# A change to a kernel

A Trainium2 kernel in raw Bass. Each change is traced through the code before it is run; then its result is given, and at the end why.

## The inputs

From the reference program:

~~~python
kernel_name = 'mk_adaln_d1_jaxref_r8_271a69'
~~~

The reference program's inputs, by name, type and shape:

~~~text
L0_attn_y_all: float32 [1, 2048, 128]
L0_attn_Wq: float32 [128, 128]
L0_attn_bq: float32 [128]
L0_attn_Wk: float32 [128, 128]
L0_attn_bk: float32 [128]
L0_attn_Wv: float32 [128, 128]
L0_attn_bv: float32 [128]
L0_attn_Wo: float32 [128, 128]
L0_attn_bo: float32 [128]
L0_ffn_w_router: float32 [128, 16]
L0_ffn_b_router: float32 [16]
L0_ffn_w1: float32 [512, 128]
L0_ffn_b1: float32 [512]
L0_ffn_w2: float32 [128, 512]
L0_ffn_b2: float32 [128]
L0_c: float32 [1, 128]
L0_wmod: float32 [128, 768]
~~~

## The kernel

This version passes the check below. Parts that the changes do not touch are left out, as marked.

~~~python
from contextlib import ExitStack
import concourse.bass as bass
from concourse import mybir
ALU = mybir.AluOpType
ACT = mybir.ActivationFunctionType
AX = mybir.AxisListType
F32 = mybir.dt.float32
F32R = mybir.dt.float32r
BF16 = mybir.dt.bfloat16
P = 128
GT = 4
GW = GT * P
# ... lines 13 to 19 stand in the diff
VECTOR_SPLITS = ()
SCALAR_NORMS = (2, 3, 4, 5, 6, 7)
VECTOR_HALVES = ()
HIDES_FROM = 1
ONE_TURNS = (1, 2, 3)
SWUNG = (0, 1, 2)
UNDER = -87.33
# ... lines 27 to 56 stand in the diff
    _, T, D = x_in.shape
    HID = w1_in.shape[0]
    NBLK = wr_in.shape[1]
# ... lines 60 to 62 left out
    NG = T // GW
    NH = HID // P
    PADS = 8 - TOPK
    KEYS = NBLK + PADS
    PER = P // NBLK
    QSCALE = float(D) ** -0.5
    assert D == P and wq_in.shape[1] == P and HID == GW and NG == 4
# ... lines 70 to 94 left out
    def run(plan, steps):
        for word in plan.split():
            steps[word[0]](int(word[1:]))
    with ExitStack() as ctx:
        def sb(name, shape, dt=F32):
            return ctx.enter_context(nc.sbuf_tensor(name, shape, dt))
        def sem(name):
            return ctx.enter_context(nc.semaphore(name))
        bank = [ctx.enter_context(nc.psum_tensor(f"bank{i}", [P, GW], F32)) for i in range(8)]
        score_bank = bank[0:3]
        turn_bank = bank[3:5]
        ctx_bank, norm_bank, proj_bank = bank[5], bank[6], bank[7]
# ... lines 107 to 110 left out
        zt_hi, zt_lo = sb("zt_hi", [P, T], F32R), sb("zt_lo", [P, T], F32R)
# ... lines 112 to 114 left out
        p_full = sb("p_full", [P, 2, GW])
        p_hi, p_lo = sb("p_hi", [P, RING, GW], F32R), sb("p_lo", [P, RING, GW], F32R)
        ctx_sb = sb("ctx_sb", [P, GW])
        hid_full = sb("hid_full", [P, 2, GW])
        hid_hi, hid_lo = sb("hid_hi", [P, NH, GW], F32R), sb("hid_lo", [P, NH, GW], F32R)
        y_sb = sb("y_sb", [P, 2, GW])
        res = sb("res", [P, 2, GW])
# ... lines 122 to 129 stand in the diff
        ga_wide, ga_row = sb("ga_wide", [P, P]), sb("ga_row", [P, P])
        gbb2_wide, gbb2_row = sb("gbb2_wide", [P, P]), sb("gbb2_row", [P, P])
        x_due, hid_last = sb("x_due", [P, 2, P]), sb("hid_last", [P, NH, GW // 2])
        back = sb("back", [P, P + 1])
        w1 = sb("w1", [P, NH, P])
        w1_t = sb("w1_t", [P, HID])
        w2, w2_gated = sb("w2", [P, HID]), sb("w2_gated", [P, HID])
        w1t_hi, w1t_lo = sb("w1t_hi", [P, HID], F32R), sb("w1t_lo", [P, HID], F32R)
        w1_full, w2_full = sb("w1_full", [P, HID]), sb("w2_full", [P, HID])
        w2t_hi, w2t_lo = sb("w2t_hi", [P, HID], F32R), sb("w2t_lo", [P, HID], F32R)
        wr = sb("wr", [P, NBLK])
# ... lines 141 to 150 stand in the diff
        gate, half_sign = sb("gate", [P, 6]), sb("half_sign", [P, 2])
        gbb2 = sb("gbb2", [P, 1])
        ident = sb("ident", [P, P])
        ident_b = sb("ident_b", [P, P], BF16)
# ... lines 155 to 161 stand in the diff
        rstd = sb("rstd", [P, 2, NT])
        neg_mean = sb("neg_mean", [P, 2, NT])
        mean_rstd = sb("mean_rstd", [P, 2, NT])
        cmax = sb("cmax", [P, NT, NG])
        nmax = sb("nmax", [P, NG, 2 * P])
        rden = sb("rden", [P, NT])
        shut_by_tensor = (NG - 1,)
        shut, spread = sb("shut", [P, GW], BF16), sb("spread", [P, P], BF16)
# ... lines 170 to 174 left out
        top8 = sb("top8", [P, GT, 8])
        marked = sb("marked", [P, GT, KEYS])
        chosen = sb("chosen", [P, GT, NBLK, PER], BF16)
# ... lines 178 to 185 stand in the diff
        pads_made = sem("pads_made")
# ... lines 187 to 197 stand in the diff
            sem(n) for n in ("w2_turned", "w2_hi_s", "w2_lo_s", "wr_mm", "wr_full_s", "wr_s"))
        stats, power_s = sem("stats"), sem("power_s")
        xn_by_act, xn_by_dve = sem("xn_by_act"), sem("xn_by_dve")
        nmax_s, score_hid = sem("nmax_s"), sem("score_hid")
        dve_step, pool_step = sem("dve_step"), sem("pool_step")
        xt_mm, nt_hi_s, nt_lo_s, z_tok_s = sem("xt_mm"), sem("nt_hi_s"), sem("nt_lo_s"), sem("z_tok_s")
        q_mm, q_hi_s, q_lo_s = sem("q_mm"), sem("q_hi_s"), sem("q_lo_s")
        turn_mm, turn_out, first_max_mm, first_max = (sem(n) for n in ("turn_mm", "turn_out", "first_max_mm", "first_max"))
        scored, p_hi_s, p_full_s, p_bank_s = sem("scored"), sem("p_hi_s"), sem("p_full_s"), sem("p_bank_s")
        p_lo_pool, p_lo_dve, pv_done = sem("p_lo_pool"), sem("p_lo_dve"), sem("pv_done")
        ctx_out = sem("ctx_out")
        logits_mm, keys_s, chosen_s, chosen_turned, keep_s = (
            sem(n) for n in ("logits_mm", "keys_s", "chosen_s", "chosen_turned", "keep_s"))
        hid_hi_s, hid_lo_dve, hid_lo_pool = (sem(n) for n in ("hid_hi_s", "hid_lo_dve", "hid_lo_pool"))
        y_mm, y_out, y_turned, res_s = (sem(n) for n in ("y_mm", "y_out", "y_turned", "res_s"))
        w2_gated_s, gbb2_mm, gbb2_row_s, x_due_s = (sem(n) for n in ("w2_gated_s", "gbb2_mm", "gbb2_row_s", "x_due_s"))
        hid_last_s, row_mm, row_res_s = sem("hid_last_s"), sem("row_mm"), sem("row_res_s")
        x_tiles = x_in.rearrange("b (g i p) d -> g p (b i) d", p=P, i=GT)
        out_tiles = out.rearrange("b (g i p) d -> g p (b i) d", p=P, i=GT)
        row = lambda v: v.rearrange("(o n) -> o n", o=1)
        def grp(a, g):
            return a[:, g * GW:(g + 1) * GW]
        def tile(a, n):
            return a[:, n * P:(n + 1) * P]
# ... lines 222 to 225 left out
        def norm_rows(n):
            return xn1[:, n] if n < NG else xn2[:, n % 2]
        def norm_half(n, first, second):
            return grp(first if n < NG else second, n % NG)
        def norm_applied(n):
            if n == 0:
                return first_applied, GT
            by_act = scalar_applies(n)
            return xn_by_act if by_act else xn_by_dve, sum(scalar_applies(k) == by_act for k in range(1, n + 1))
# ... lines 235 to 264 left out
        value_cols = norm_bank[:, 0:P]
        back_cols, gate_cols = (norm_bank[:, k * P:(k + 1) * P] for k in (0, 1))
        up_bank, down_bank, router_cols = ctx_bank, ctx_bank, ctx_bank[:, 0:NBLK]
        def first_bank(i):
            return (norm_bank, turn_bank[1])[i]
# ... lines 270 to 286 left out
        def _(sp):
            def load(dst, src, done):
                sp.dma_start(dst, src).then_inc(done, 16)
            def load_column(n, src, done):
                load(cols[:, n:n + 1], src.rearrange("(p o) -> p o", o=1), done)
            def load_x(g):
                load(tokens(x, g), x_tiles[g], x_in_s[g])
            def load_bias(n, src, done):
                load(bias_pad[0:1, n, :], row(src), done)
            for i in range(2):
                load(x[:, 2 * i:2 * i + 2, :], x_tiles[0][:, 2 * i:2 * i + 2, :], x_in_s[0] if i else x_first_s)
            load(wk[:], wk_in, wk_in_s)
            sp.wait_ge(pads_made, 1)
            load_bias(BQ, bq_in, bias_qk_in_s)
            load_bias(BK, bk_in, bias_qk_in_s)
            load_x(1)
            load(wmod[:, 2 * D:], wmod_in[:, 2 * D:], mod2_in_s)
            load(w1[:], w1_in.rearrange("(p m) d -> p m d", p=P), w1_in_s)
            load(wv[:], wv_in, wv_in_s)
# ... lines 306 to 313 stand in the diff
            load(wr[:], wr_in, wr_in_s)
            load(br_row[:], row(br_in), wr_in_s)
            for n in range(NG):
# ... lines 317 to 324 left out
        def _(pool):
# ... lines 326 to 329 left out
            def step(ins):
                ahead(ins)
                pool.wait_ge(pool_step, steps[0])
# ... lines 333 to 349 left out
            def token_halves(g):
                pool.wait_ge(*norm_applied(g))
# ... lines 352 to 354 left out
            def gates():
# ... lines 356 to 360 left out
                pool.tensor_scalar(ga_wide[:], ident[:], 0.0, gate[:, GA:GA + 1], ALU.mult, ALU.add).then_inc(gate_s, 1)
                pool.wait_ge(b2_in_s, 16)
                step(pool.tensor_scalar(gbb2[:], gate[:, GB:GB + 1], cols[:, B2:B2 + 1], None, ALU.mult))
                pool.tensor_scalar(gbb2_wide[:], ident[:], 0.0, gbb2[:], ALU.mult, ALU.add).then_inc(gate_s, 1)
            def prepare(i):
                if i == 0:
                    pool.memset(pow_half[:], -0.5)
                    step(pool.memset(ident[:], 0.0))
                    pool.affine_select(out=ident[:], in_=ident[:], compare_op=ALU.not_equal, fill=1.0, base=0,
                                       pattern=[[-1, P]], channel_multiplier=1).then_inc(ident_made, 1)
                elif i == 6:
                    pool.wait_ge(mod_out, 1)
                    gates()
                elif i == 1:
# ... lines 375 to 383 stand in the diff
                    step(pool.memset(unseen[:], 0.0))
                    pool.affine_select(out=unseen[:], in_=unseen[:], compare_op=ALU.is_ge, fill=FAR, base=0,
                                       pattern=[[1, P]], channel_multiplier=-1).then_inc(unseen_made, 1)
# ... lines 387 to 389 left out
                elif i == 11:
                    pool.wait_ge(wr_full_s, 1)
                    pool.wait_ge(wr_in_s, 32)
                    step(pool.tensor_tensor(wr_full[0:1, :], wr_full[0:1, :], br_row[:], ALU.add))
                    step(pool.tensor_copy(wr_halves[:, 0, :], wr_full[:]))
# ... lines 395 to 399 left out
                elif i == 12:
                    pool.wait_ge(gbb2_row_s, 1)
                    pool.wait_ge(*emptied(f"o{NG - 1}", 1))
# ... lines 403 to 408 stand in the diff
                    step(pool.affine_select(out=spread_full[:], in_=spread_full[:], compare_op=ALU.is_ge, fill=0.0, base=0,
                                            pattern=[[1, P]], channel_multiplier=-PER))
                    step(pool.affine_select(out=spread_full[:], in_=spread_full[:], compare_op=ALU.is_ge, fill=0.0,
                                            base=PER - 1, pattern=[[-1, P]], channel_multiplier=PER))
# ... lines 413 to 423 left out
            run(GPSIMD_PLAN, {"z": prepare, "j": first_half_power, "p": power, "u": token_halves, "l": split, "k": hidden_low})
        @block.scalar
        def _(act):
            act.dma_start(cols[:, C:C + 1], c_in.rearrange("o p -> p o")).then_inc(c_in_s, 16)
            act.dma_start(wmod[:, 0:2 * D], wmod_in[:, 0:2 * D]).then_inc(mod1_in_s, 16)
            act.dma_start(wq[:], wq_in).then_inc(wq_in_s, 16)
            act.wait_ge(warm_made, 1)
            nc.scalar.activation(warm[:, 1:2], warm[:, 0:1], ACT.Exp)
# ... lines 432 to 449 stand in the diff
                elif i == 6:
                    act.wait_ge(w1_turned, 1)
                    nc.scalar.copy(w1_t[:], up_bank[:]).then_inc(w1_t_s, 1)
                elif i == 11:
                    act.wait_ge(mod_out, 1)
                    act.wait_ge(base_made, 1)
                    nc.scalar.activation(lift2[:, 1:], base[:, 1:], ACT.Identity, scale=one_cb[:])
                    nc.scalar.copy(lift2[:, 0:1], mod[:, SB_:SB_ + 1]).then_inc(lift_s, 1)
                elif i == 12:
                    act.wait_ge(wr_mm, 1)
                    nc.scalar.copy(wr_full[:], router_cols).then_inc(wr_full_s, 1)
                elif i == 9:
                    act.wait_ge(w1_mm, 1)
                    nc.scalar.copy(w1_full[:], up_bank[:]).then_inc(w1_full_s, 1)
                elif i == 7:
                    act.wait_ge(w1_bias_s, 1)
                    nc.scalar.copy(w1t_hi[:], w1_full[:]).then_inc(w1_hi_s, 1)
                elif i == 13:
                    act.wait_ge(w2_in_s, 16)
                    act.wait_ge(gate_s, 1)
                    nc.scalar.activation(w2_gated[:], w2[:], ACT.Identity, scale=gate[:, GB:GB + 1]).then_inc(w2_gated_s, 1)
                elif i == 14:
                    act.wait_ge(gbb2_mm, 1)
                    nc.scalar.copy(gbb2_row[:], proj_bank[:, 0:P]).then_inc(gbb2_row_s, 1)
                elif i == 15:
                    store_row(act, 0)
                elif i == 8:
                    act.wait_ge(w2_turned, 1)
                    nc.scalar.copy(w2_full[:], down_bank[:])
                    nc.scalar.copy(w2t_hi[:], down_bank[:]).then_inc(w2_hi_s, 1)
            def apply(n):
                k = n // NG
                act.wait_ge(power_s, n + 1)
                if n == 0 or n == NG:
                    act.wait_ge(ones_made, n // NG + 1)
                elif n >= NG + 2:
                    act.wait_ge(xt_mm, n - 1)
                for i in range(GT):
                    t = n % NG * GT + i
                    last = nc.scalar.activation(norm_rows(n)[:, i, 1:], x[:, t, 1:], ACT.Identity,
                                                bias=mean_rstd[:, k, t:t + 1], scale=rstd[:, k, t:t + 1])
                last.then_inc(xn_by_act, 1)
            def first_high(i):
                half = slice(i * GW // 2, (i + 1) * GW // 2)
                act.wait_ge(xt_mm if i else first_turned, 1)
                nc.scalar.copy(zt_hi[:, half], first_bank(i)[:, 0:GW // 2]).then_inc(nt_hi_s if i else first_hi, 1)
            def norm_high(n):
                act.wait_ge(xt_mm, n + 1)
                nc.scalar.copy(norm_half(n, zt_hi, h_hi), norm_bank[:]).then_inc(nt_hi_s, 1)
            def q_high(g):
                act.wait_ge(q_mm, g + 1)
                nc.scalar.copy(grp(g_hi, g), proj_bank[:]).then_inc(q_hi_s, 1)
            def exps(t):
# ... lines 503 to 510 left out
                if whole(t):
                    nc.scalar.activation(p_last[:], src, ACT.Exp).then_inc(p_hi_s, 1)
                    return
                nc.scalar.activation(p_hi[:, s, w:], src, ACT.Exp).then_inc(p_hi_s, 1)
                if vector_splits(t):
                    nc.scalar.activation(src, src, ACT.Exp).then_inc(p_bank_s, 1)
                else:
# ... lines 518 to 520 left out
                    nc.scalar.activation(p_full[:, n % 2, w:], src, ACT.Exp).then_inc(p_full_s, 1)
            def ctx_copy(g):
# ... lines 523 to 525 left out
                nc.scalar.copy(ctx_sb[:], ctx_bank[:]).then_inc(ctx_out, 1)
            def keep_copy(g):
                act.wait_ge(chosen_turned, g + 1)
                if g in shut_by_tensor:
                    nc.scalar.copy(shut[:], norm_bank[:, 0:GW // 2].bitcast(BF16)).then_inc(keep_s, 1)
                else:
# ... lines 532 to 535 left out
                    nc.scalar.copy(keeps, chose).then_inc(keep_s, 1)
            def hidden(n):
# ... lines 538 to 541 left out
                if by_tensor:
                    half = GW // 2
                    nc.scalar.activation(hid_hi[:, n % NH, 0:half], turned_bank(f"h{n}")[:, 0:half], ACT.Relu).then_inc(hid_hi_s, 1)
                    nc.scalar.activation(hid_last[:, n % NH, :], turned_bank(f"h{n}")[:, half:], ACT.Relu).then_inc(hid_last_s, 1)
                    return
                nc.scalar.copy(hid_hi[:, n % NH, :], hid_full[:, n % 2, :]).then_inc(hid_hi_s, 1)
            def y_copy(n):
                g, part = n, result_part(n)
                act.wait_ge(y_mm, NH * (n + 1))
                if n == 0:
                    act.wait_ge(gate_s, 2)
                elif n >= 2:
                    act.wait_ge(y_turned, g - 1)
                nc.scalar.activation(y_sb[:, g % 2, part], y_bank(n)[:, part], ACT.Identity, bias=gbb2[:]).then_inc(y_out, 1)
# ... lines 556 to 558 left out
        def _(dve):
            steps = [0]
            def step(ins):
                steps[0] += 1
                ins.then_inc(dve_step, 1)
                dve.wait_ge(dve_step, steps[0])
# ... lines 565 to 585 left out
            def first_apply(i):
                dve.wait_ge(power_s if i else first_power, 1)
                if i == 0:
                    dve.wait_ge(ones_made, 1)
                for t in (2 * i, 2 * i + 1):
                    nc.vector.tensor_scalar(norm_rows(0)[:, t, 1:], x[:, t, 1:], mv[:, 0, t, 0:1],
                                            rstd[:, 0, t:t + 1], ALU.subtract, ALU.mult).then_inc(first_applied, 1)
# ... lines 593 to 599 left out
            def first_low(i):
                half = slice(i * GW // 2, (i + 1) * GW // 2)
                dve.wait_ge(nt_hi_s if i else first_hi, 1)
                last = nc.vector.tensor_tensor(zt_lo[:, half], first_bank(i)[:, 0:GW // 2], zt_hi[:, half].bitcast(F32),
                                               ALU.subtract)
                if i:
                    last.then_inc(nt_lo_s, 1)
            def norm_low(n):
                dve.wait_ge(nt_hi_s, n + 1)
                nc.vector.tensor_tensor(norm_half(n, zt_lo, h_lo), norm_bank[:],
                                        norm_half(n, zt_hi, h_hi).bitcast(F32), ALU.subtract).then_inc(nt_lo_s, 1)
            def q_low(g):
                dve.wait_ge(q_hi_s, g + 1)
                nc.vector.tensor_tensor(grp(g_lo, g), proj_bank[:], grp(g_hi, g).bitcast(F32),
                                        ALU.subtract).then_inc(q_lo_s, 1)
            def row_max(k):
# ... lines 616 to 618 left out
                if g == 0:
                    dve.wait_ge(first_max_mm, r + 1)
                    if r == 0:
                        dve.wait_ge(ones_made, 2)
# ... lines 623 to 638 left out
            def shift(g):
                dve.wait_ge(*filled(f"b{g}"))
                dve.wait_ge(q_lo_s, g + 1)
# ... lines 642 to 648 left out
            def hide(t):
# ... lines 650 to 654 left out
                nc.vector.tensor_tensor(later, later, unseen[:], ALU.add).then_inc(score_hid, 1)
# ... lines 656 to 660 left out
            def attention_out(g):
                for half in range(2):
                    src = turned_bank(f"o{g}", half)[:].rearrange("p (i d) -> p i d", i=2)
                    t = g * GT + 2 * half
                    dve.wait_ge(*filled(f"o{g}", half))
# ... lines 666 to 706 left out
            def hidden(n):
# ... lines 708 to 713 left out
                nc.vector.scalar_tensor_tensor(out=hid_full[:, n % 2, :], in0=turned_bank(f"h{n}")[:], scalar=0.0,
                                               in1=grp(keep, g), op0=ALU.max, op1=ALU.mult).then_inc(turn_out, 1)
# ... lines 716 to 727 left out
            def finish(n):
                g, part = n, result_part(n)
                if g >= 2:
                    dve.wait_ge(stored[g - 2], 16)
                dve.wait_ge(y_turned, n + 1)
# ... lines 733 to 749 stand in the diff
                                                   in1=fold_hi[:].bitcast(F32), op0=ALU.mult,
                                                   op1=ALU.subtract).then_inc(fold_lo_s, 1)
                elif i == 5:
                    dve.wait_ge(ga_row_s, 1)
                    nc.vector.tensor_tensor(back[:, 0:P], back_cols, ga_row[:], ALU.mult).then_inc(back_s, 1)
                elif i == 6:
                    dve.wait_ge(w1_full_s, 1)
                    dve.wait_ge(b1_in_s, 16)
# ... lines 758 to 766 stand in the diff
                    dve.wait_ge(x_due_s, 1)
                    dve.wait_ge(stored[NG - 3], 16)
                dve.wait_ge(row_mm, i + 1)
                nc.vector.tensor_tensor(res[:, (NG - 1) % 2, t * P:(t + 1) * P], row_bank(i)[:, 0:P], x_due[:, i, :],
                                        ALU.add).then_inc(row_res_s, 1)
            nc.vector.memset(filler[:], 0.0).then_inc(filler_made, 1)
            nc.vector.memset(warm[:, 0:1], 0.0).then_inc(warm_made, 1)
            nc.vector.memset(xn1[:, :, :, 0:1], 1.0).then_inc(ones_made, 1)
            step(nc.vector.memset(back[:, P:P + 1], 0.0))
            nc.vector.memset(back[0:1, P:P + 1], 1.0)
# ... lines 777 to 788 stand in the diff
        def _(pe):
            mm = nc.tensor.matmul
            def three(dst, w_hi, w_lo, m_hi, m_lo, hi_wait=None, lo_wait=None, start=True, stop=True):
                if hi_wait:
                    pe.wait_ge(*hi_wait)
                mm(dst, w_hi, m_hi, start=start, stop=False)
                mm(dst, w_lo, m_hi, start=False, stop=False)
                if lo_wait:
                    pe.wait_ge(*lo_wait)
                return mm(dst, w_hi, m_lo, start=False, stop=stop)
            def turn_free(word, k=0):
                n = turn_of[word] + k
                if n >= 2:
                    pe.wait_ge(turn_out, n - 1)
# ... lines 803 to 814 stand in the diff
                    elif n == 2:
                        pe.wait_ge(back_s, 1)
                elif n == NG:
                    pe.wait_ge(nt_lo_s, NG)
                    pe.wait_ge(ones_made, 2)
# ... lines 820 to 837 stand in the diff
                g, r, c = chunk_of[k]
                w = chunk_width(g, r, c)
                if g > 0:
                    dst = turned_bank(f"a{k}")
# ... lines 842 to 849 stand in the diff
                last = mm(dst[:, 0:w], tile(g_hi, g * GT + r), zt_hi[:, c * GW:c * GW + w], start=True, stop=not masked)
                if masked:
                    if k == 0:
                        pe.wait_ge(causal_made, 1)
                        pe.wait_ge(copies_made, 1)
                    last = mm(dst[:, w - P:w], ident_b[:], causal[:], start=False, stop=True)
                last.then_inc(turn_mm if g > 0 else first_max_mm, 1)
            def turn_max(g):
                dst = turned_bank(f"b{g}")
# ... lines 859 to 863 left out
                if one_turn(g):
                    last = nc.tensor.transpose(tile(dst, 0), nmax[:, g, 0:P], ident[:])
                else:
                    for r in range(GT):
                        last = nc.tensor.transpose(tile(dst, r), nmax[:, g, Q * r:Q * r + P], ident[:])
                last.then_inc(turn_mm, 1)
            def first_passes(t):
                g, j = tile_of[t]
                w = from_col[t]
                dst = score_bank[t % SCORE_BANKS]
# ... lines 874 to 882 stand in the diff
                if j == 0:
                    pe.wait_ge(q_hi_s, g + 1)
                    pe.wait_ge(nt_lo_s, g + 1)
                high = g_hi[:, g * GW + w:(g + 1) * GW]
                mm(dst[:, w:], tile(zt_hi, j), high, start=True, stop=False)
                mm(dst[:, w:], tile(zt_lo, j), high, start=False, stop=False)
            def score(t):
                g, j = tile_of[t]
                w = from_col[t]
                dst = score_bank[t % SCORE_BANKS]
                if t not in SCORED_AHEAD:
                    first_passes(t)
                if j == 0:
                    pe.wait_ge(q_lo_s, g + 1)
# ... lines 897 to 902 left out
            def weigh(t):
# ... lines 904 to 913 left out
                if whole(t):
                    pe.wait_ge(p_hi_s, t + 1)
                    mm(ctx_bank[:, w:], norm_rows(g)[:, GT - 1, :], p_last[:], start=False, stop=True).then_inc(pv_done, 1)
                    return
                three(ctx_bank[:, w:], z_hi[:, j, :], z_lo[:, j, :], p_hi[:, s, w:], p_lo[:, s, w:],
                      (p_hi_s, t + 1), split_done(t), start=(j == 0), stop=(j == GT * (g + 1) - 1)).then_inc(pv_done, 1)
# ... lines 920 to 926 stand in the diff
                    turn_free(f"o{g}", half)
                    for i in range(2):
                        last = mm(dst[:, 2 * i * P:2 * i * P + P + 1], tile(ctx_sb, 2 * half + i), back[:],
                                  start=True, stop=True)
                    last.then_inc(turn_mm, 1)
            def router(g):
                halves = wr_halves[:].rearrange("p s e -> p (s e)")
                if g in SWUNG:
                    pe.wait_ge(nt_hi_s, NG + g + 1)
                    pe.wait_ge(nt_lo_s, NG + g + 1)
# ... lines 937 to 939 left out
                    mm(norm_bank[0:Q, :], halves, grp(h_lo, g), start=False, stop=True).then_inc(logits_mm, 1)
                    return
                sums = [sums_bank(g)[:, i * 2 * NBLK:(i + 1) * 2 * NBLK] for i in range(GT)]
                if g == NG - 1:
                    pe.wait_ge(*score_free(TILES - 1))
                    pe.wait_ge(nt_hi_s, NG + g + 1)
                else:
                    pe.wait_ge(nt_lo_s, NG + g + 1)
                for i in range(GT):
                    mm(sums[i], tile(h_hi, g * GT + i), halves, start=(i == 0), stop=False)
                pe.wait_ge(nt_lo_s, NG + g + 1)
# ... lines 951 to 966 left out
            def hidden(n):
                g, m = n // NH, n % NH
                dst = turned_bank(f"h{n}")
# ... lines 970 to 977 left out
                if m == 0:
                    pe.wait_ge(nt_lo_s, NG + g + 1)
# ... lines 980 to 982 left out
            def shut_channels(n):
                pe.wait_ge(keep_s, n // NH + 1)
                mm(turned_bank(f"h{n}")[:], spread[:], shut[:], start=False, stop=True).then_inc(turn_mm, 1)
# ... lines 986 to 991 left out
            def down(n):
                k, m = n // NH, n % NH
                g, part = k, result_part(k)
                if m == 0:
                    if k == 0:
                        pe.wait_ge(w2_lo_s, 1)
                        pe.wait_ge(q_lo_s, NG)
# ... lines 999 to 1006 left out
            def turn_y(n):
# ... lines 1008 to 1015 left out
                for i in range(part.start // P, part.stop // P):
                    last = nc.tensor.transpose(tile(result_bank(n), i), tile(y_sb[:, g % 2], i), ident[:])
                last.then_inc(y_turned, 1)
            def prepare(i):
# ... lines 1020 to 1030 stand in the diff
                    pe.wait_ge(wk_in_s, 16)
                    mm(score_bank[2][:, 0:P], wk[:], lift1[:], start=False, stop=True).then_inc(wqk_mm, 1)
                elif i == 10:
                    pe.wait_ge(ident_made, 1)
                    pe.wait_ge(bias_qk_in_s, 32)
                    mm(score_bank[1][:, 0:P], bias_pad[:, BQ, :], ident[:], start=True, stop=False)
                    mm(score_bank[2][:, 0:P], bias_pad[:, BK, :], ident[:], start=True, stop=False)
                elif i == 2:
                    pe.wait_ge(wqk_t_s, 2)
# ... lines 1040 to 1063 stand in the diff
                    for m in range(NH):
                        last = nc.tensor.transpose(tile(up_bank, m), w1[:, m, :], ident[:])
# ... lines 1066 to 1072 stand in the diff
                    pe.wait_ge(wr_full_s, 1)
                    for m in range(NH):
                        last = nc.tensor.transpose(tile(down_bank, m), dealt(w2_gated[:])[:, m], ident[:])
                    last.then_inc(w2_turned, 1)
# ... lines 1077 to 1094 stand in the diff
        'L0_attn_Wo', 'L0_attn_bo', 'L0_ffn_w_router', 'L0_ffn_b_router', 'L0_ffn_w1', 'L0_ffn_b1', 'L0_ffn_w2',
        'L0_ffn_b2', 'L0_c', 'L0_wmod']
_OUTS = [((1, 2048, 128), 'float32')]
# ... lines 1098 to 1115 left out
~~~

## The check

Each version is built for the chip and then run in the instruction-level simulator with its race detector on. The run must end, and the outputs must be finite and agree with the reference within bounds. A version can fail by a data race, a semaphore race, a deadlock, NaN or inf, wrong values, a read of memory that it has not written, or a refusal by the build. The simulator fills memory that was never written with NaN and refuses most reads of bytes that still belong to an earlier tile. The race detector takes semaphore waits and drains, with what follows from them, as order. Queue order serves between TensorE's matmuls and transposes, except in the row-tile case below; on another engine it does not order a compute instruction's write after an earlier compute instruction's read, whatever the distance. It also counts as data races, when nothing orders them, two engines on one PSUM bank and 32-partition quadrant, reads included; two matmuls from different row tiles of one tiling mode into one bank and quadrant; and two Pool instructions in which different Q7 cores both read or both write the same 16 partitions, the cores being counted from each operand's start partition. A wait on an engine's compute instruction covers its earlier compute instructions. Most reads of SBUF or PSUM bytes last written under another tensor's name are refused, padding included.

## Change 1, to the kernel above

~~~diff
--- before.py
+++ after.py
@@ -13,7 +13,7 @@
 EPS = 1e-5
 FAR = -1e30
 FURTHEST = 3e38
-WAKE = 8
+WAKE = 32
 Q = 32
 RING = 6
 SCORE_BANKS = 3
@@ -27,30 +27,30 @@
 SCORED_AHEAD = (0, 1, 2, 4, 5, 6)
 FIRST_MAXES = ("a0", "a1", "a2", "a3")
 TENSOR_PLAN = """
-i1 i0 i3 z0 i2 z10 z1 n0 z2 z6 z3 q0 z4 z7 a0 a1 a2 a3 n1 p2 p1 p0 b0 q1 s0 s1 a4 a5 z5 s2 a6 s3 a7 n2 w0 a8 a9
-w1 w2 w3 a10 a11 p4 z9 p6 z8 b1 q2 o0 n3 s4 a12 p5 a13 s5 s6 a14 s7 a15 a16 w4 s8 a17 w5 a18 s9 a19 q3 a20 s10
-a21 w6 a22 s11 a23 w7 a24 w8 b2 w9 a25 w10 s12 a26 s13 a27 s14 w11 s15 a28 a29 w12 s16 o1 s17 s18 s19 a30 a31
-s20 w13 s21 a32 w14 a33 s22 a34 w15 a35 s23 w16 a36 a37 w17 w18 a38 a39 n4 w19 w20 b3 w21 r0 w22 s24 s25 h0 z11
-s26 w23 s27 s28 m0 s29 w24 n5 o2 s30 s31 h1 s32 r1 w25 w26 w27 h2 s33 w28 s34 w29 m1 w30 h3 n6 s35 s36 s37 r2
-s38 w31 w32 w33 h4 w34 w35 w36 s39 m2 w37 w38 w39 h5 d0 o3 d1 d2 d3 h6 h7 d4 h8 d5 h9 d6 n7 d7 h10 r3 d8 h11 d9
-d10 m3 y0 h12 v12 h13 v13 y1 d11 h14 v14 h15 v15 d12 d13 y2 d14 d15 t0 y3 t1
+z0 z10 z1 f0 f1 z2 z6 q0 z4 z3 a0 a1 a2 a3 n1 p1 z7 b0 p0 q1 s0 p2 z5 a4 a5 s1 s2 s3 a6 n2 a7 w0 a8 a9 w1 w2
+w3 a10 a11 p4 z9 p6 z8 b1 q2 o0 s4 n3 a12 p5 a13 s5 s6 a14 s7 a15 a16 w4 s8 a17 s9 a18 w5 a19 q3 a20 s10 a21
+w6 a22 s11 a23 w7 a24 w8 b2 w9 w10 a25 s12 a26 w11 s13 s14 a27 a28 s15 a29 s16 o1 s17 s18 a30 w12 a31 w13 s19
+a32 w14 a33 s20 a34 s21 s22 a35 w15 a36 w16 a37 w17 a38 n4 w18 a39 w19 s23 w20 b3 r0 w21 s24 s25 s26 w22 w23
+s27 s28 o2 m0 w24 s29 w25 s30 s31 n5 h0 w26 s32 w27 s33 r1 w28 s34 s35 w29 h1 s36 s37 z11 m1 w30 w31 n6 h2 h3
+s38 w32 w33 s39 r2 d0 h4 w34 w35 w36 w37 w38 w39 h5 d1 o3 d2 d3 h6 m2 h7 d4 h8 d5 h9 d6 n7 h10 d7 r3 h11 d8
+h12 d9 y0 m3 h13 y1 v12 v13 d10 d11 h14 v14 h15 v15 d12 y2 d13 d14 d15 t0 y3 t1
 """
 SCALAR_PLAN = """
-z0 z1 j0 j1 z3 z6 z11 q0 z4 n1 z9 a2 q1 e0 z5 e1 e2 n2 e3 c0 z13 z12 a3 z8 q2 e4 n3 e5 e6 e7 e8 q3 e9 e10 e11
-e12 e13 c1 e14 e15 e16 z7 e17 e18 e19 e20 a4 e21 n4 e22 e23 a5 e24 e25 e26 c2 m0 e27 e28 e29 n5 e30 h0 e31 e32
-a6 h1 e33 m1 e34 n6 e35 e36 e37 z14 h2 h3 e38 e39 c3 h4 m2 h5 y0 h6 h7 a7 h8 n7 h9 y1 h10 m3 h11 h12 h13 y2 h14
-h15 y3 z15
+z0 z2 j0 z1 z3 j1 q0 z6 z4 z11 n1 a2 z9 q1 e0 z5 e1 e2 e3 n2 z13 c0 z12 a3 q2 z8 e4 n3 e5 e6 e7 e8 e9 q3 e10
+e11 e12 e13 c1 e14 e15 e16 e17 e18 e19 z7 a4 e20 n4 e21 a5 e22 e23 e24 e25 c2 e26 e27 e28 m0 e29 e30 n5 e31
+e32 h0 e33 e34 a6 z14 m1 e35 h1 e36 n6 h2 e37 e38 e39 h3 c3 h4 h5 y0 m2 h6 h7 a7 h8 n7 y1 h9 h10 h11 m3 h12
+h13 y2 h14 h15 y3 z15
 """
 VECTOR_PLAN = """
-j0 z0 j1 a0 z1 a1 g1 z3 u0 u1 z10 g2 v1 s0 s1 s2 s3 q0 n1 b0 g3 s4 s5 z5 s6 s7 q1 s8 s9 s10 s11 n2 b1 x0 s12 s13
-s14 q2 s15 s16 n3 s17 i8 s18 s19 i9 s20 s21 i10 s22 s23 s24 i11 b2 s25 z6 s26 s27 q3 s28 s29 g4 x1 g5 s30 i20
-s31 s32 s33 s34 s35 i21 s36 s37 i22 s38 s39 n4 i23 b3 m0 c0 h0 x2 n5 g6 h1 m1 c1 n6 i36 h2 h3 i37 m2 i38 c2 i39
-h4 h5 x3 g7 h6 h7 h8 h9 n7 h10 m3 c3 h11 f0 k12 k13 f1 k14 k15 f2 f3 t0 t1
+j0 j1 z1 a0 a1 z2 g1 u0 z3 u1 g2 v1 z10 s0 s1 s2 s3 q0 n1 b0 g3 q1 s4 z5 s5 s6 s7 s8 s9 s10 s11 n2 b1 x0 s12
+s13 s14 q2 s15 s16 n3 s17 s18 i8 s19 i9 s20 s21 i10 s22 s23 s24 i11 b2 s25 s26 g4 s27 s28 s29 x1 z6 s30 g5 s31
+s32 s33 s34 s35 s36 i20 i21 q3 s37 s38 n4 s39 i22 i23 b3 m0 c0 x2 h0 n5 g6 m1 c1 i36 i37 h1 h2 n6 h3 i38 m2
+i39 c2 h4 h5 x3 g7 h6 h7 h8 h9 n7 h10 m3 c3 h11 k12 k13 f0 f1 k14 k15 f2 f3 t0 t1
 """
 GPSIMD_PLAN = """
-z0 z1 z4 j0 j1 u0 p1 z7 p2 z6 z8 l0 l1 l2 p3 u1 z11 u2 l4 l5 l6 l7 l8 l9 z10 l10 l12 l13 l14 l15 l16 l17 l18 p4
-l19 l20 l21 p5 l22 z9 u3 l24 l25 l26 l27 l28 l29 l30 p6 l31 k0 l32 l33 k1 l34 l35 l36 k2 l37 l38 k3 k4 k5 p7 k6
-k7 k8 k9 k10 k11 z12
+z0 z1 z7 z8 j0 j1 p1 p2 z6 u0 l0 l1 l2 p3 z13 z4 u1 l4 l5 z10 l6 l7 l8 l9 l10 z11 u2 l12 l13 l14 l15 l16 l17
+p4 l18 p5 l19 l20 l21 z9 l22 u3 l24 l25 l26 l27 l28 l29 l30 l31 l32 p6 k0 l33 l34 k1 l35 k2 l36 l37 l38 k3 k4
+k5 p7 k6 k7 k8 k9 z12 k10 k11
 """
 def adaln_attention_sparse_ffn(nc, x_in, wq_in, bq_in, wk_in, bk_in, wv_in, bv_in, wo_in, bo_in,
                                wr_in, br_in, w1_in, b1_in, w2_in, b2_in, c_in, wmod_in, out):
@@ -122,8 +122,9 @@
         future, unseen = sb("future", [P, GW]), sb("unseen", [P, P])
         wq, wk, wv, wo = (sb(n, [P, P]) for n in ("wq", "wk", "wv", "wo"))
         wq_t, wk_t, wv_t = (sb(n, [P, P]) for n in ("wq_t", "wk_t", "wv_t"))
-        bias_pad = sb("bias_pad", [P, 4, P])
+        bias_pad = sb("bias_pad", [P, 2, P])
         b1_row, br_row = sb("b1_row", [1, HID]), sb("br_row", [1, NBLK])
+        bo_row, bo_gated = sb("bo_row", [1, P]), sb("bo_gated", [1, P])
         base = sb("base", [P, P])
         lift1, lift2 = sb("lift1", [P, P]), sb("lift2", [P, P])
         fold_hi, fold_lo = sb("fold_hi", [P, P], F32R), sb("fold_lo", [P, P], F32R)
@@ -141,10 +142,10 @@
         wr_full = sb("wr_full", [P, NBLK])
         wr_halves = sb("wr_halves", [P, 2, NBLK], F32R)
         wmod = sb("wmod", [P, 6 * D])
-        cols = sb("cols", [P, 2])
-        C, B2 = range(2)
-        BQ, BK, BV, BO = range(4)
-        silu = sb("silu", [P, 4])
+        cols = sb("cols", [P, 3])
+        C, B2, BV = range(3)
+        BQ, BK = range(2)
+        silu = sb("silu", [P, 3])
         mod, one_cb = sb("mod", [P, 6]), sb("one_cb", [P, 1])
         SA, CA, GA, GB, SB_, CB = range(6)
         MOD_TILE = (0, 1, 2, 5, 3, 4)
@@ -155,7 +156,7 @@
         causal_full, causal = sb("causal_full", [P, P]), sb("causal", [P, P], BF16)
         pow_half = sb("pow_half", [P, GT])
         warm = sb("warm", [P, 2])
-        filler = sb("filler", [P, GW], BF16)
+        filler = sb("filler", [P, P], BF16)
         keep = sb("keep", [P, T], BF16)
         st = sb("st", [P, 2, NT, 6])
         mv = sb("mv", [P, 2, NT, 2])
@@ -178,8 +179,8 @@
         x_in_s = [sem(f"x_loaded{g}") for g in range(NG)]
         c_in_s, mod1_in_s, mod2_in_s, wq_in_s, wk_in_s, wv_in_s, wo_in_s = (
             sem(n) for n in ("c_loaded", "wmod1_loaded", "wmod2_loaded", "wq_loaded", "wk_loaded", "wv_loaded", "wo_loaded"))
-        bias_qk_in_s, bias_vo_in_s, w1_in_s, b1_in_s, w2_in_s, wr_in_s, b2_in_s = (
-            sem(n) for n in ("bias_qk_loaded", "bias_vo_loaded", "w1_loaded", "b1_loaded", "w2_loaded", "router_loaded", "b2_loaded"))
+        bias_qk_in_s, bv_in_s, bo_in_s, w1_in_s, b1_in_s, w2_in_s, wr_in_s, b2_in_s = (
+            sem(n) for n in ("bias_qk_loaded", "bv_loaded", "bo_loaded", "w1_loaded", "b1_loaded", "w2_loaded", "router_loaded", "b2_loaded"))
         x_first_s, first_applied = sem("x_first_loaded"), sem("first_applied")
         first_stats, first_power, first_turned, first_hi = (
             sem(n) for n in ("first_stats", "first_power", "first_turned", "first_hi"))
@@ -187,11 +188,12 @@
         stored = [sem(f"stored{g}") for g in range(NG)]
         ident_made, copies_made, causal_made, future_made, unseen_made, warm_made, filler_made, base_made, ones_made, keys_made, spread_made = (
             sem(n) for n in ("ident_made", "copies_made", "causal_made", "future_made", "unseen_made", "warm_made", "filler_made", "base_made", "ones_made", "keys_made", "spread_made"))
-        exp_c_s, silu_s, mod_mm, mod_out, lift_s, gate_s = (
-            sem(n) for n in ("exp_c_s", "silu_s", "mod_mm", "mod_out", "lift_s", "gate_s"))
+        tanh_c_s, silu_s, mod_mm, mod_out, lift_s, gate_s = (
+            sem(n) for n in ("tanh_c_s", "silu_s", "mod_mm", "mod_out", "lift_s", "gate_s"))
         wqk_mm, wqk_t_s, fold_mm, fold_hi_s, fold_lo_s = (
             sem(n) for n in ("wqk_mm", "wqk_t_s", "fold_mm", "fold_hi_s", "fold_lo_s"))
-        wv_mm, wv_t_s, back_mm, ga_row_s, back_s = (sem(n) for n in ("wv_mm", "wv_t_s", "back_mm", "ga_row_s", "back_s"))
+        wv_mm, wv_t_s, back_mm, ga_row_s, back_s, back_bias_s = (
+            sem(n) for n in ("wv_mm", "wv_t_s", "back_mm", "ga_row_s", "back_s", "back_bias_s"))
         w1_turned, w1_t_s, w1_mm, w1_full_s, w1_bias_s, w1_hi_s, w1_lo_s = (
             sem(n) for n in ("w1_turned", "w1_t_s", "w1_mm", "w1_full_s", "w1_bias_s", "w1_hi_s", "w1_lo_s"))
         w2_turned, w2_hi_s, w2_lo_s, wr_mm, wr_full_s, wr_s = (
@@ -306,8 +308,8 @@
             load_x(2)
             load(w2[:], w2_in, w2_in_s)
             load(wo[:], wo_in, wo_in_s)
-            load_bias(BV, bv_in, bias_vo_in_s)
-            load_bias(BO, bo_in, bias_vo_in_s)
+            load_column(BV, bv_in, bv_in_s)
+            load(bo_row[:], row(bo_in), bo_in_s)
             load_column(B2, b2_in, b2_in_s)
             load_x(3)
             load(b1_row[:], row(b1_in), b1_in_s)
@@ -375,9 +377,10 @@
                     step(pool.memset(causal_full[:], 0.0))
                     step(pool.affine_select(out=causal_full[:], in_=causal_full[:], compare_op=ALU.is_ge, fill=FAR, base=0,
                                             pattern=[[-1, P]], channel_multiplier=1))
+                    pool.tensor_copy(ident_b[:], ident[:]).then_inc(copies_made, 1)
                     pool.tensor_copy(causal[:], causal_full[:]).then_inc(causal_made, 1)
                 elif i == 7:
-                    step(pool.memset(future[:, GW - P:], 0.0))
+                    step(pool.memset(future[:], 0.0))
                     pool.affine_select(out=future[:, GW - P:], in_=future[:, GW - P:], compare_op=ALU.is_ge, fill=FAR, base=0,
                                        pattern=[[-1, P]], channel_multiplier=1).then_inc(future_made, 1)
                 elif i == 8:
@@ -403,6 +406,12 @@
                     for i in range(2):
                         last = pool.tensor_tensor(x_due[:, i, :], x[:, NT - 2 + i, :], gbb2_row[:], ALU.add)
                     last.then_inc(x_due_s, 1)
+                elif i == 13:
+                    pool.wait_ge(ga_row_s, 1)
+                    pool.wait_ge(bo_in_s, 16)
+                    step(pool.tensor_tensor(bo_gated[:], bo_row[:], ga_row[0:1, :], ALU.mult))
+                    pool.wait_ge(back_s, 1)
+                    pool.tensor_tensor(back[0:1, 0:P], back[0:1, 0:P], bo_gated[:], ALU.add).then_inc(back_bias_s, 1)
                 elif i == 4:
                     ahead(pool.memset(unchosen[:, :, NBLK:], 0.0))
                     step(pool.memset(spread_full[:], FAR))
@@ -432,18 +441,25 @@
             def prepare(i):
                 if i == 0:
                     act.wait_ge(c_in_s, 16)
-                    nc.scalar.activation(silu[:, 0:1], cols[:, C:C + 1], ACT.Exp, scale=-1.0).then_inc(exp_c_s, 1)
+                    nc.scalar.activation(silu[:, 0:1], cols[:, C:C + 1], ACT.Identity, scale=0.5)
+                    nc.scalar.activation(silu[:, 1:2], cols[:, C:C + 1], ACT.Tanh, scale=0.5).then_inc(tanh_c_s, 1)
+                    act.wait_ge(tanh_c_s, 1)
+                    nc.scalar.activation(silu[:, 2:3], silu[:, 1:2], ACT.Identity, scale=silu[:, 0:1],
+                                         bias=silu[:, 0:1]).then_inc(silu_s, 1)
+                elif i == 2:
+                    act.wait_ge(mod_mm, 2)
+                    nc.scalar.copy(lift1[:, 0:1], proj_bank[:, SA:SA + 1]).then_inc(lift_s, 1)
                 elif i == 1:
                     act.wait_ge(wqk_mm, 1)
                     nc.scalar.copy(wq_t[:], score_bank[1][:, 0:P]).then_inc(wqk_t_s, 1)
-                    act.wait_ge(wqk_mm, 2)
-                    nc.scalar.copy(wk_t[:], score_bank[2][:, 0:P]).then_inc(wqk_t_s, 1)
                 elif i == 3:
                     act.wait_ge(fold_mm, 1)
                     nc.scalar.activation(fold_hi[:], score_bank[0][:, 0:P], ACT.Identity, scale=QSCALE).then_inc(fold_hi_s, 1)
                 elif i == 4:
                     act.wait_ge(wv_mm, 1)
-                    nc.scalar.copy(wv_t[:], value_cols).then_inc(wv_t_s, 1)
+                    act.wait_ge(bv_in_s, 16)
+                    nc.scalar.copy(wv_t[:, 1:], value_cols[:, 1:])
+                    nc.scalar.activation(wv_t[:, 0:1], value_cols[:, 0:1], ACT.Identity, bias=cols[:, BV:BV + 1]).then_inc(wv_t_s, 1)
                 elif i == 5:
                     act.wait_ge(back_mm, 1)
                     nc.scalar.copy(ga_row[:], gate_cols).then_inc(ga_row_s, 1)
@@ -733,17 +749,14 @@
                 nc.vector.tensor_tensor(res[:, g % 2, part], result_bank(n)[:, part],
                                         tokens(x, g).rearrange("p i d -> p (i d)")[:, part], ALU.add).then_inc(res_s, 1)
             def prepare(i):
-                if i == 0:
-                    dve.wait_ge(exp_c_s, 1)
-                    step(nc.vector.tensor_scalar(silu[:, 1:2], silu[:, 0:1], 1.0, None, ALU.add))
-                    step(nc.vector.reciprocal(silu[:, 2:3], silu[:, 1:2]))
-                    nc.vector.tensor_tensor(silu[:, 3:4], cols[:, C:C + 1], silu[:, 2:3], ALU.mult).then_inc(silu_s, 1)
-                elif i == 1:
+                if i == 1:
                     dve.wait_ge(mod_mm, 1)
                     dve.wait_ge(base_made, 1)
                     nc.vector.scalar_tensor_tensor(out=lift1[:, 1:], in0=base[:, 1:], scalar=score_bank[0][:, CA:CA + 1],
-                                                   in1=base[:, 1:], op0=ALU.mult, op1=ALU.add)
-                    nc.vector.tensor_copy(lift1[:, 0:1], score_bank[0][:, SA:SA + 1]).then_inc(lift_s, 1)
+                                                   in1=base[:, 1:], op0=ALU.mult, op1=ALU.add).then_inc(lift_s, 1)
+                elif i == 2:
+                    dve.wait_ge(wqk_mm, 2)
+                    nc.vector.tensor_copy(wk_t[:], score_bank[2][:, 0:P]).then_inc(wqk_t_s, 1)
                 elif i == 3:
                     dve.wait_ge(fold_hi_s, 1)
                     nc.vector.scalar_tensor_tensor(out=fold_lo[:], in0=score_bank[0][:, 0:P], scalar=QSCALE,
@@ -758,9 +771,9 @@
                     bias = w1_full[0:1, :].rearrange("p (m q) -> p m q", m=NH)
                     nc.vector.tensor_tensor(bias, bias, dealt(b1_row[:]), ALU.add).then_inc(w1_bias_s, 1)
                 elif i == 10:
-                    dve.wait_ge(mod_mm, 2)
-                    nc.vector.tensor_copy(mod[:, 2:6], score_bank[1][:, 2:6])
-                    nc.vector.tensor_scalar(one_cb[:], score_bank[1][:, CB:CB + 1], 1.0, None, ALU.add).then_inc(mod_out, 1)
+                    dve.wait_ge(mod_mm, 3)
+                    nc.vector.tensor_copy(mod[:, 2:6], score_bank[0][:, 2:6])
+                    nc.vector.tensor_scalar(one_cb[:], score_bank[0][:, CB:CB + 1], 1.0, None, ALU.add).then_inc(mod_out, 1)
             def row_finish(i):
                 t = GT // 2 + i
                 if i == 0:
@@ -777,12 +790,11 @@
             nc.vector.memset(xn2[:, :, :, 0:1], 1.0)
             nc.vector.memset(bias_pad[:], 0.0).then_inc(pads_made, 1)
             nc.vector.memset(keys[:], FURTHEST).then_inc(keys_made, 1)
-            nc.vector.memset(future[:, 0:GW - P], 0.0)
-            nc.vector.memset(nmax[:], 0.0).then_inc(ones_made, 1)
             dve.wait_ge(ident_made, 1)
             step(nc.vector.tensor_copy(base[:], ident[:]))
             nc.vector.memset(base[0:1, 1:], -1.0).then_inc(base_made, 1)
-            nc.vector.tensor_copy(ident_b[:], ident[:]).then_inc(copies_made, 1)
+            nc.vector.memset(nmax[:, 0, :], 0.0)
+            nc.vector.memset(nmax[:, 1:, 0:P], 0.0).then_inc(ones_made, 1)
             run(VECTOR_PLAN, {"z": prepare, "j": first_stat, "a": first_apply, "v": apply, "u": first_low, "g": norm_stats, "n": norm_low, "q": q_low, "s": row_max, "b": shift,
                               "i": hide, "l": split, "x": attention_out, "m": logits, "c": choose, "h": hidden, "k": hidden_low, "f": finish, "t": row_finish})
         @block.tensor
@@ -803,12 +815,8 @@
                 else:
                     pe.wait_ge(first_max, 3 + n)
             def turn_norm(n):
-                if n > 0:
-                    pe.wait_ge(*norm_applied(n))
-                else:
-                    pe.wait_ge(ident_made, 1)
-                    pe.wait_ge(ones_made, 1)
-                if 0 < n < NG:
+                pe.wait_ge(*norm_applied(n))
+                if n < NG:
                     pe.wait_ge(nt_lo_s, n)
                     if n == 1:
                         pe.wait_ge(wv_t_s, 1)
@@ -820,18 +828,27 @@
                 elif n > NG:
                     pe.wait_ge(keep_s, n - NG)
                 for i in range(GT):
-                    if n == 0:
-                        pe.wait_ge(first_applied, i + 1)
-                    dst = tile(norm_bank, i) if n > 0 else tile(first_bank(i // 2), i % 2)
-                    last = nc.tensor.transpose(dst, norm_rows(n)[:, i, :], ident[:])
-                    if n == 0 and i == 1:
-                        last.then_inc(first_turned, 1)
+                    last = nc.tensor.transpose(tile(norm_bank, i), norm_rows(n)[:, i, :], ident[:])
                 last.then_inc(xt_mm, 1)
+            def turn_first(half):
+                if half == 0:
+                    pe.wait_ge(ident_made, 1)
+                    pe.wait_ge(ones_made, 1)
+                for i in range(2):
+                    pe.wait_ge(first_applied, 2 * half + i + 1)
+                    last = nc.tensor.transpose(tile(first_bank(half), i), norm_rows(0)[:, 2 * half + i, :], ident[:])
+                last.then_inc(xt_mm if half else first_turned, 1)
             def project_q(g):
                 if g == 0:
+                    pe.wait_ge(fold_hi_s, 1)
+                    pe.wait_ge(nt_hi_s, 1)
+                    mm(proj_bank[:], fold_hi[:], grp(zt_hi, 0), start=True, stop=False)
                     pe.wait_ge(fold_lo_s, 1)
-                else:
-                    pe.wait_ge(q_lo_s, g)
+                    mm(proj_bank[:], fold_lo[:], grp(zt_hi, 0), start=False, stop=False)
+                    pe.wait_ge(nt_lo_s, 1)
+                    mm(proj_bank[:], fold_hi[:], grp(zt_lo, 0), start=False, stop=True).then_inc(q_mm, 1)
+                    return
+                pe.wait_ge(q_lo_s, g)
                 three(proj_bank[:], fold_hi[:], fold_lo[:], grp(zt_hi, g), grp(zt_lo, g),
                       (nt_hi_s, g + 1), (nt_lo_s, g + 1)).then_inc(q_mm, 1)
             def find_max(k):
@@ -842,8 +859,6 @@
                     turn_free(f"a{k}")
                 else:
                     dst = first_max_bank(r)
-                    if r == 1:
-                        pe.wait_ge(mod_out, 1)
                 if r == 0:
                     pe.wait_ge(q_hi_s, g + 1)
                 masked = c == g and masked_by_tensor(g)
@@ -874,9 +889,8 @@
                 if t >= SCORE_BANKS:
                     pe.wait_ge(*score_free(t - SCORE_BANKS))
                 elif t == 0:
-                    pe.wait_ge(fold_lo_s, 1)
+                    pe.wait_ge(mod_out, 1)
                 elif t == 1:
-                    pe.wait_ge(mod_out, 1)
                     pe.wait_ge(first_max, 2)
                 else:
                     pe.wait_ge(first_max, 1)
@@ -920,7 +934,7 @@
             def project_out(g):
                 pe.wait_ge(ctx_out, g + 1)
                 if g == 0:
-                    pe.wait_ge(back_s, 1)
+                    pe.wait_ge(back_bias_s, 1)
                     pe.wait_ge(ones_made, 2)
                 for half in range(2):
                     dst = turned_bank(f"o{g}", half)
@@ -1020,11 +1034,10 @@
                 if i == 0:
                     pe.wait_ge(silu_s, 1)
                     pe.wait_ge(mod1_in_s, 16)
-                    for n in range(2):
-                        last = mm(score_bank[0][:, n:n + 1], tile(wmod, n), silu[:, 3:4], start=True, stop=True)
-                    last.then_inc(mod_mm, 1)
+                    for n, dst in ((CA, score_bank[0]), (SA, proj_bank)):
+                        mm(dst[:, n:n + 1], tile(wmod, n), silu[:, 2:3], start=True, stop=True).then_inc(mod_mm, 1)
                 elif i == 1:
-                    pe.wait_ge(lift_s, 1)
+                    pe.wait_ge(lift_s, 2)
                     pe.wait_ge(ones_made, 1)
                     pe.wait_ge(wq_in_s, 16)
                     mm(score_bank[1][:, 0:P], wq[:], lift1[:], start=False, stop=True).then_inc(wqk_mm, 1)
@@ -1040,24 +1053,21 @@
                     mm(score_bank[0][:, 0:P], wq_t[:], wk_t[:], start=True, stop=True).then_inc(fold_mm, 1)
                 elif i == 3:
                     pe.wait_ge(mod2_in_s, 16)
-                    pe.wait_ge(wqk_t_s, 1)
+                    pe.wait_ge(fold_lo_s, 1)
                     for n in range(2, 6):
-                        last = mm(score_bank[1][:, n:n + 1], tile(wmod, MOD_TILE[n]), silu[:, 3:4], start=True, stop=True)
+                        last = mm(score_bank[0][:, n:n + 1], tile(wmod, MOD_TILE[n]), silu[:, 2:3], start=True, stop=True)
                     last.then_inc(mod_mm, 1)
                 elif i == 4:
                     pe.wait_ge(wv_in_s, 16)
-                    pe.wait_ge(bias_vo_in_s, 32)
                     pe.wait_ge(nt_lo_s, 1)
-                    mm(value_cols, wv[:], lift1[:], start=True, stop=False)
-                    mm(value_cols, bias_pad[:, BV, :], ident[:], start=False, stop=True).then_inc(wv_mm, 1)
+                    mm(value_cols, wv[:], lift1[:], start=True, stop=True).then_inc(wv_mm, 1)
                 elif i == 5:
                     pe.wait_ge(wo_in_s, 16)
                     pe.wait_ge(wv_t_s, 1)
                     pe.wait_ge(gate_s, 1)
                     pe.wait_ge(nt_lo_s, 2)
-                    mm(back_cols, wv_t[:], wo[:], start=True, stop=False)
-                    mm(back_cols, ident[:], bias_pad[:, BO, :], start=False, stop=True)
-                    mm(gate_cols, ga_wide[:], ident[:], start=True, stop=True).then_inc(back_mm, 1)
+                    mm(back_cols, wv_t[:], wo[:], start=True, stop=True)
+                    nc.tensor.transpose(gate_cols, ga_wide[:], ident[:]).then_inc(back_mm, 1)
                 elif i == 6:
                     pe.wait_ge(w1_in_s, 16)
                     pe.wait_ge(ident_made, 1)
@@ -1066,7 +1076,7 @@
                     last.then_inc(w1_turned, 1)
                 elif i == 7:
                     pe.wait_ge(w1_t_s, 1)
-                    pe.wait_ge(lift_s, 2)
+                    pe.wait_ge(lift_s, 3)
                     mm(up_bank[:], lift2[:], w1_t[:], start=True, stop=True).then_inc(w1_mm, 1)
                 elif i == 8:
                     pe.wait_ge(w2_gated_s, 1)
@@ -1077,18 +1087,19 @@
                 elif i == 11:
                     pe.wait_ge(gate_s, 2)
                     pe.wait_ge(q_lo_s, NG)
-                    mm(proj_bank[:, 0:P], gbb2_wide[:], ident[:], start=True, stop=True).then_inc(gbb2_mm, 1)
+                    nc.tensor.transpose(proj_bank[:, 0:P], gbb2_wide[:], ident[:]).then_inc(gbb2_mm, 1)
                 elif i == 9:
                     pe.wait_ge(wr_in_s, 32)
-                    pe.wait_ge(lift_s, 2)
+                    pe.wait_ge(lift_s, 3)
                     pe.wait_ge(ctx_out, 1)
                     mm(router_cols, lift2[:], wr[:], start=True, stop=True).then_inc(wr_mm, 1)
             def wake(i):
-                mm(ctx_bank[:, 0:GW // 2], filler[:, 0:P], filler[:, 0:GW // 2], start=True, stop=True)
+                for _ in range(2):
+                    mm(ctx_bank[:, 0:P], filler[:], filler[:], start=True, stop=True)
             pe.wait_ge(filler_made, 1)
             for _ in range(WAKE):
-                mm(ctx_bank[:], filler[:, 0:P], filler[:], start=True, stop=True)
-            run(TENSOR_PLAN, {"i": wake, "z": prepare, "n": turn_norm, "q": project_q, "a": find_max, "b": turn_max,
+                mm(ctx_bank[:, 0:P], filler[:], filler[:], start=True, stop=True)
+            run(TENSOR_PLAN, {"i": wake, "z": prepare, "f": turn_first, "n": turn_norm, "q": project_q, "a": find_max, "b": turn_max,
                               "p": first_passes, "s": score, "w": weigh, "o": project_out, "r": router, "m": turn_choice, "h": hidden,
                               "v": shut_channels, "d": down, "t": down_rows, "y": turn_y})
 _INS = ['L0_attn_y_all', 'L0_attn_Wq', 'L0_attn_bq', 'L0_attn_Wk', 'L0_attn_bk', 'L0_attn_Wv', 'L0_attn_bv',
~~~

### Trace

1. Hunks in order.
- WAKE 8 to 32; all four plans reordered; `i` wakes dropped; `f0 f1` replace `n0`; Scalar and Vector `z2` and Pool `z13` added.
- `bias_pad` [P,2,P]; `bo_row`, `bo_gated`; `cols` 3 wide; `silu` 3 wide; `filler` [P,P].
- Semaphores `bv_in_s`, `bo_in_s`, `tanh_c_s`, `back_bias_s`.
- Pool: `ident_b` copy moved in, `future` memset widened, bias add to `back` row 0.
- Scalar: tanh silu, SA column, `wv_t` with bias. Vector: `wk_t`, `mod` from score_bank[0], `nmax` memset in parts.
- Tensor: `turn_first`, `project_q(0)` spread out, SA column in proj_bank, gates in score_bank[0], transposes for wide matmuls, lift_s counts 2 and 3.

2. Silu. silu0 = 0.5c, silu1 = tanh(0.5c), then silu1*silu0+silu0 = 0.5c(1+tanh(c/2)) = c·sigmoid(c). `act.wait_ge(tanh_c_s, 1)` stands before the read, and a wait covers earlier instructions, so silu0 is landed as well. The `scale` and `bias` pointers are [P,1], which the Trainium skill's ScalarE page allows.

3. mod_mm. Tensor z0 increments it twice: CA in score_bank[0] col 1, SA in proj_bank col 0; z3 makes 3. Vector z1 waits 1, Scalar z2 waits 2, Vector z10 waits 3. While Vector reads score_bank[0], the PE writes proj_bank, then banks 1 and 2 (z10): no shared bank. The next PE write to score_bank[0] is z2 after `wqk_t_s` 2, where Vector z2 follows z1. The next proj_bank write is q0 behind `fold_hi_s`, from Scalar z3, which follows z2. Both reads are ordered.

4. lift_s has two incrementing engines. Could z11 fill in for Vector z1 at `wait_ge(lift_s, 2)`? z11 waits mod_out, which needs mod_mm 3, which needs fold_lo_s, which needs this very wait. Not possible. wqk_t_s likewise has two sources, but its shown wait is for both.

5. Gate columns move to score_bank[0] after `fold_lo_s`, which follows `fold_hi_s`, so both fold readers are finished. Vector z10 reads cols 2:6 and raises mod_out. `first_passes(0)` now waits mod_out before `start=True`. find_max r=1 lost its mod_out wait, which guarded score_bank[1]; that bank now only has Scalar z1's read, ordered through wqk_t_s, fold and q_hi_s. The old t==0 wait held no first_max, whereas t==1 and t==2 did, so score_bank[0] holds no first maximum.

6. Value bias. Old: `bias_pad[:, BV, :]` against ident put bv into column 0. New: the activation on col 0 adds `cols[:, BV]` per partition: out[m,0]+bv[m], the same. wv_t_s sits on the second activation and covers the first. The column is loaded with bv_in_s 16 and awaited.

7. Output bias. Old: back = (wv_t^T wo + bo in row 0)·ga. New: Vector writes back, then Pool adds bo·ga to row 0. `ga_wide[p,j]=ga[p]`, and its transpose gives ga[j] in every row, so `ga_row[0:1]` is right. The product is held by `step`, the add waits `back_s`, and o0 waits `back_bias_s`. Column P of back is untouched and ordered by ones_made 2. The fp32 transpose clears bits in norm_bank, but back_cols is complete; the data stays.

8. Does Pool z13 block a cycle? Pool first has z6 (gate_s for PE z5), l0-l2 and p3. It needs Scalar z5 (after e0) and Vector z5 (after s4). s4 needs a4, issued after PE z5; z5 needs n1's low half and gate_s. l2 needs s2, before o0. p3 needs g3, before Vector q1. None needs o0. No cycle.

9. Pool constants. `ident_b` reads ident after stepped causal instructions, and a wait on them covers ident's affine_select. `copies_made` is awaited in find_max k==0. `future` is memset whole with a step before the select; whether its reader's lines wait is left out, but future_made now covers all of it.

10. nmax: [P,4,256]. Group 0 is cleared whole; its transposes read up to 96+128=224. Groups 1-3 are in ONE_TURNS and read 0:P, which is cleared. filler [P,P] is read exactly. bias_pad slots 0 and 1 are both zeroed before the loads.

11. First turns. f0 waits first_applied 1, 2 and raises first_turned; f1 waits 3, 4 and raises xt_mm to 1. Then n1 waits nt_lo_s 1 and wv_t_s. q0 waits fold_hi, nt_hi, fold_lo, nt_lo in order before each operand. Same three products.

12. p0 now runs after b0, alongside Vector's shift(0). Could shift write g_hi, which p0 reads? The shift lines are left out. In the passing plan p4 and p6 precede b1 while p5 follows it and s4; all must agree, and score's remaining pass uses the low half, so g_hi cannot be what shift changes. Closed by that inference.

13. Turn order. PE: b0, a4..a11, b1, o0, a12..a24, b2, a25..a29, o1, a30..a39, b3, o2, h0.. Vector: b0, s4..s11, b1, x0, s12..s24, b2, s25..s29, x1, s30..s39, b3, x2, h0.. They match; `z6`, `q3` and hides sit between without swapping turns.

14. Delayed waits. Vector q3 stands after i21: it needs s21 and a36, both before PE s24, which wants q_lo_s 4. Scalar z7 waits Vector z6 behind x1, which needs o1, after c1; earlier than e19. Scalar z14 waits PE z11, behind s37, which needs e34: e34 precedes z14. PE m1 needs c1, which needs r1, before it. i36 and i37 need s36 and s37, issued before m1. No cycle.

15. Banks after reordering. Scalar z14 reads proj_bank; d0 comes after r2, which waits nt_hi_s 7 from Scalar n6, after z14. ctx_bank: z9's read precedes e0, whose p_hi_s gates w0; z8 precedes e4, which gates w4.

16. Tail: PE `h12 d9 y0 m3 h13 y1 v12 v13`. h13's turn_free needs h11, reached through r3 and c3, without PE m3. y1 now stands before v12's keep_s wait; result_bank and turn_y's waits are left out, so a clash with m3's bank cannot be shown. k12 and k13 precede f0, and h14 waits only k12. z12 between k9 and k10 needs gbb2_row and o3's emptying, both earlier.

17. Weighing: each changed wait is replaced by one that implies it, the algebra agrees, and the long waits form no cycle. The riskiest new access is Pool's read and write of `back[0:1, 0:P]`, closed by `pool.wait_ge(back_s, 1)` and `pe.wait_ge(back_bias_s, 1)`. Remaining doubt lies in the unseen result banks at the tail. The forecast is a pass.

Verdict before the run: it passes the check (chance of passing: 80 in 100).

### Result

The version passed the check. It also gave the right result on a Trainium2 chip.

## Why change 1 passed

A near version failed with a data race:

~~~text
PsumBankConflict: PSUM bank conflict (core 0): DVE READ(bank0) and the earlier PE WRITE(bank0) both use PSUM bank 0, partitions 0-31, and nothing orders them: the earlier instruction is PE instruction #34 and engine DVE is only synchronized with PE instructions through #33.
Prior Instruction I-1239 :  PE Matmult out=[dt.float32@bank0_set:[[512, 128], [1, 1]]] in=[dt.float32@silu_set+2:[[3, 128], [1, 1]], dt.float32@wmod_set:[[768, 128], [1, 128]]] start_tensor_calc=True stop_tensor_calc=True tile_size=(128, 128) tile_position=(0, 0)  update:S[mod_mm]++1
[cut]
~~~

From that version to this one (the hunks that bear on the fault; 4 others are left out):

~~~diff
--- before.py
+++ after.py
@@ -449,5 +449,5 @@
                 elif i == 2:
                     act.wait_ge(mod_mm, 2)
-                    nc.scalar.copy(lift1[:, 0:1], score_bank[0][:, SA:SA + 1]).then_inc(lift_s, 1)
+                    nc.scalar.copy(lift1[:, 0:1], proj_bank[:, SA:SA + 1]).then_inc(lift_s, 1)
                 elif i == 1:
                     act.wait_ge(wqk_mm, 1)
@@ -1036,6 +1035,6 @@
                     pe.wait_ge(silu_s, 1)
                     pe.wait_ge(mod1_in_s, 16)
-                    for n in (CA, SA):
-                        mm(score_bank[0][:, n:n + 1], tile(wmod, n), silu[:, 2:3], start=True, stop=True).then_inc(mod_mm, 1)
+                    for n, dst in ((CA, score_bank[0]), (SA, proj_bank)):
+                        mm(dst[:, n:n + 1], tile(wmod, n), silu[:, 2:3], start=True, stop=True).then_inc(mod_mm, 1)
                 elif i == 1:
                     pe.wait_ge(lift_s, 2)
~~~

The easiest place to break is the two-column start of the modulation. Tensor `z0` raises `mod_mm` after each column, and Vector `z1` starts at `dve.wait_ge(mod_mm, 1)`, reading `score_bank[0][:, CA:CA + 1]` while the second matmul may still run. This is kept right by `for n, dst in ((CA, score_bank[0]), (SA, proj_bank))`: the second matmul writes another bank. Scalar then reads `proj_bank[:, SA:SA + 1]` after `act.wait_ge(mod_mm, 2)`.

The near version wrote both columns to `score_bank[0]`. Its message names PE #34, with output at offset 0 of bank0 and wmod at offset 0, which is the SA column; DVE was synchronized only through #33, the CA matmul. The DVE read is not named; it is likely Vector `z1`. Different columns do not help: the check, and the Trainium skill's page on PSUM, count two engines on one bank and quadrant.

In the kernel before the change both columns also shared the bank, but `last.then_inc(mod_mm, 1)` fired only after the second.

Later PE writes to `score_bank[0]` are held too: `z2` waits `wqk_t_s` 2, which Vector `z2` raises after `z1`, and `z3` waits `fold_lo_s`.

The trace in hindsight. The forecast was right. Step 3 decided it: it pairs Vector's `score_bank[0]` read with PE's next writes and finds "no shared bank", the very pair that failed in the near version.

Step 17 is false in "each changed wait is replaced by one that implies it". The `mod_out` wait for r == 1 in `find_max` is removed with none in its place; it is not needed because the gate columns left `score_bank[1]`, as step 5 says.

Step 12 rested on an inference about the left-out lines of `shift`, step 5 on an unseen `first_max_bank`, and step 16 on unseen result banks and waits. The pass settles these for the check: no race or deadlock was reported.

To carry over. When one semaphore increment after a pair of matmuls is split into one per matmul so that a reader can start early, check that the matmul still to run writes a different PSUM bank from the one being read.
